# Raw Bass metaformer layer: column attention, batch-normalised recurrence run as speculative segments, and a checked serial fallback

A Trainium2 kernel in raw Bass, reviewed for correctness before it was run.

## The reference

~~~python
import numpy as np
import jax
import jax.numpy as jnp
def _softmax(x, axis=-1):
    return jax.nn.softmax(x, axis=axis)
def _gelu(x):
    return jax.nn.gelu(x, approximate=True)
def _silu(x):
    return jax.nn.silu(x)
def _sigmoid(x):
    return jax.nn.sigmoid(x)
def _layernorm(x, axis=-1, eps=1e-05):
    m = jnp.mean(x, axis=axis, keepdims=True)
    v = jnp.var(x, axis=axis, keepdims=True)
    return (x - m) / jnp.sqrt(v + eps)
def _scatter_add(tgt, idx, src, axis=0):
    return tgt.at[idx].add(src)
def _segment_sum(src, seg, n):
    return jax.ops.segment_sum(src, seg, n)
kernel_name = 'mk_metaformer_d1_conv_nhwc128_r4_95fa12'
def setup_inputs(seed: int=0):
    np.random.seed(seed)
    _w = jnp.asarray
    def _rec_inputs():
        import jax
        import jax.numpy as jnp
        _gk = jax.random.key(seed)
        x = -0.000125 + 0.9999 * jax.random.normal(jax.random.fold_in(_gk, 1), (16, 32, 32, 32), jnp.float32)
        return x
    x = _rec_inputs()
    def _L0_conv_setup():
        import jax, jax.numpy as jnp
        import numpy as np
        N, C, H, W = (16, 32, 32, 32)
        key = jax.random.key(seed)
        ks = jax.random.split(key, 11)
        u = lambda k, shape: jax.random.uniform(k, shape, jnp.float32, 0.1, 0.9)
        return {'x': jax.random.normal(ks[0], (N, C, H, W), jnp.float32), 'Wq': jax.random.normal(ks[1], (C, C), jnp.float32) / np.float32(np.sqrt(C)), 'Wk': jax.random.normal(ks[2], (C, C), jnp.float32) / np.float32(np.sqrt(C)), 'Wv': jax.random.normal(ks[3], (C, C), jnp.float32) / np.float32(np.sqrt(C)), 'rq': u(ks[4], (C, H, H)), 'rk': u(ks[5], (C, H, H)), 'rv': u(ks[6], (C, H, H)), 'Gq': u(ks[7], (1,)), 'Gk': u(ks[8], (1,)), 'Gv1': u(ks[9], (1,)), 'Gv2': u(ks[10], (1,))}
    _L0_conv_all = _L0_conv_setup()
    _L0_conv_in = {k: v for k, v in _L0_conv_all.items() if k in ('Wq', 'Wk', 'Wv', 'rq', 'rk', 'rv', 'Gq', 'Gk', 'Gv1', 'Gv2')}
    del _L0_conv_all
    def _L0_ffn_setup():
        import jax, jax.numpy as jnp
        import numpy as np
        BN_EPS = 1e-05
        key = jax.random.key(seed)
        k1, k2, k3 = jax.random.split(key, 3)
        B, T, I, H = (16, 512, 32, 32)
        x = jax.random.normal(k1, (B, T, I), dtype=jnp.float32)
        W = jax.random.normal(k2, (H, I), dtype=jnp.float32) * (1.0 / np.sqrt(I))
        V = jnp.linalg.qr(jax.random.normal(k3, (H, H), dtype=jnp.float32))[0]
        gamma = jnp.ones((H,), dtype=jnp.float32)
        beta = jnp.zeros((H,), dtype=jnp.float32)
        return {'x': x, 'W': W, 'V': V, 'gamma': gamma, 'beta': beta}
    _L0_ffn_all = _L0_ffn_setup()
    _L0_ffn_in = {k: v for k, v in _L0_ffn_all.items() if k in ('W', 'V', 'gamma', 'beta')}
    del _L0_ffn_all
    return {'x': x, 'L0_conv_Wq': _L0_conv_in['Wq'], 'L0_conv_Wk': _L0_conv_in['Wk'], 'L0_conv_Wv': _L0_conv_in['Wv'], 'L0_conv_rq': _L0_conv_in['rq'], 'L0_conv_rk': _L0_conv_in['rk'], 'L0_conv_rv': _L0_conv_in['rv'], 'L0_conv_Gq': _L0_conv_in['Gq'], 'L0_conv_Gk': _L0_conv_in['Gk'], 'L0_conv_Gv1': _L0_conv_in['Gv1'], 'L0_conv_Gv2': _L0_conv_in['Gv2'], 'L0_ffn_W': _L0_ffn_in['W'], 'L0_ffn_V': _L0_ffn_in['V'], 'L0_ffn_gamma': _L0_ffn_in['gamma'], 'L0_ffn_beta': _L0_ffn_in['beta']}
def reference(x, L0_conv_Wq, L0_conv_Wk, L0_conv_Wv, L0_conv_rq, L0_conv_rk, L0_conv_rv, L0_conv_Gq, L0_conv_Gk, L0_conv_Gv1, L0_conv_Gv2, L0_ffn_W, L0_ffn_V, L0_ffn_gamma, L0_ffn_beta):
    import jax
    import jax.numpy as jnp
    def _L0_conv_ref(x, Wq, Wk, Wv, rq, rk, rv, Gq, Gk, Gv1, Gv2):
        import jax, jax.numpy as jnp
        import numpy as np
        N, C, H, W = (16, 32, 32, 32)
        d = np.float32(np.sqrt(C))
        q = jnp.einsum('oc,ncij->noij', Wq, x)
        k = jnp.einsum('oc,ncij->noij', Wk, x)
        v = jnp.einsum('oc,ncij->noij', Wv, x)
        qk = jnp.einsum('ncij,nchj->nihj', q, k) / d
        qrq = jnp.einsum('ncij,chi->nihj', q, rq) / d
        krk = jnp.einsum('ncij,chi->nihj', k, rk) / d
        weight = jax.nn.softmax(qk + Gq * qrq + Gk * krk, axis=3)
        out = jnp.einsum('nihj,nchj->ncij', weight, Gv1 * v) + jnp.einsum('nihj,chi->ncij', weight, Gv2 * rv)
        return out
    def _L0_ffn_ref(x, W, V, gamma, beta):
        import jax, jax.numpy as jnp
        import numpy as np
        BN_EPS = 1e-05
        B, T, H = (x.shape[0], x.shape[1], W.shape[0])
        Wx = jnp.einsum('bti,hi->bth', x, W)
        flat = Wx.reshape(B * T, H)
        mean = jnp.mean(flat, axis=0)
        var = jnp.var(flat, axis=0)
        Wx = ((flat - mean) * jax.lax.rsqrt(var + BN_EPS) * gamma + beta).reshape(B, T, H)
        Vt = V.T
        def step(yt, wx_t):
            yt = jax.nn.sigmoid(wx_t + yt @ Vt)
            return (yt, yt)
        y0 = jnp.zeros((B, H), dtype=Wx.dtype)
        _, ys = jax.lax.scan(step, y0, jnp.swapaxes(Wx, 0, 1))
        return jnp.swapaxes(ys, 0, 1)
    def _gn(v, G=32, eps=1e-05):
        B_, H_, W_, C_ = v.shape
        g = v.reshape(B_, H_, W_, G, C_ // G)
        m = jnp.mean(g, axis=(1, 2, 4), keepdims=True)
        s = jnp.var(g, axis=(1, 2, 4), keepdims=True)
        return ((g - m) / jnp.sqrt(s + eps)).reshape(v.shape)
    def _ln_c(v, eps=1e-06):
        m = jnp.mean(v, axis=-1, keepdims=True)
        s = jnp.var(v, axis=-1, keepdims=True)
        return (v - m) / jnp.sqrt(s + eps)
    def _ln_t(v, eps=1e-05):
        m = jnp.mean(v, axis=-1, keepdims=True)
        s = jnp.var(v, axis=-1, keepdims=True)
        return (v - m) / jnp.sqrt(s + eps)
    def _to_tokens(v):
        B_, H_, W_, C_ = v.shape
        return v.reshape(B_, H_ * W_, C_)
    def _from_tokens(t, like):
        return t.reshape(like.shape)
    x = x + _L0_conv_ref(_ln_c(x), L0_conv_Wq, L0_conv_Wk, L0_conv_Wv, L0_conv_rq, L0_conv_rk, L0_conv_rv, L0_conv_Gq, L0_conv_Gk, L0_conv_Gv1, L0_conv_Gv2)
    t = _to_tokens(x)
    t = t + _L0_ffn_ref(_ln_t(t), L0_ffn_W, L0_ffn_V, L0_ffn_gamma, L0_ffn_beta)
    x = _from_tokens(t, x)
    return x
_drawn_inputs = setup_inputs
def setup_inputs(seed=0):
    import zlib
    import numpy as np
    out = dict(_drawn_inputs(seed))
    spreads = {'L0_ffn_gamma': (1.0, 0.6), 'L0_ffn_beta': (0.0, 0.456)}
    factors = {'L0_conv_rq': 3.801, 'L0_conv_rk': 6.431}
    for name, (base, spread) in spreads.items():
        noise = np.random.default_rng([zlib.crc32(name.encode()), seed]).standard_normal(out[name].shape)
        drawn = base * np.exp(spread * noise) if base else spread * noise
        out[name] = jnp.asarray(drawn.astype(out[name].dtype))
    for name, factor in factors.items():
        out[name] = (out[name] * factor).astype(out[name].dtype)
    return out
~~~

## The kernel

A first version; none has passed the check yet.

The kernel keeps all sixteen images on chip as 4 groups by 32 channels on the partitions. It runs layer norm, attention with relative terms, a second layer norm, batch norm and the sigmoid recurrence without leaving SBUF. The 1024-step recurrence is cut into 128 segments of 8 tokens that advance together in four streams, after 12 warm-up rounds that use the contraction of the recurrence to forget the wrong start state. The end states of the last warm-up round and of the final round are then compared. A serial pass runs only if they disagree by more than 2^-21.

~~~python
from contextlib import ExitStack
import concourse.bass as bass
from concourse import mybir
P = 128
G = 4
Q = 4
C = 32
COLS = Q * C * C
IMG = C * C
BANK = 512
ROWS = 4
BLOCKS = C // ROWS
STREAMS = 4
SEG = C // STREAMS
GROUPS = SEG // ROWS
WARM = 12
ROUNDS = WARM + SEG
SEGMENTS = C * STREAMS
AGREE = 2.0 ** -21
LN1_EPS = 1e-6
LN2_EPS = 1e-5
BN_EPS = 1e-5
ALU = mybir.AluOpType
ACT = mybir.ActivationFunctionType
F32 = mybir.dt.float32
I32 = mybir.dt.int32
AX_X = mybir.AxisListType.X
def metaformer_kernel(nc, x, Wq, Wk, Wv, rq, rk, rv, Gq, Gk, Gv1, Gv2, W, V, gamma, beta, out):
    d = float(C) ** 0.5
    x_dram = x.rearrange("(q g) c i j -> q (g c) (i j)", g=G)
    out_dram = out.rearrange("(q g) c i j -> (g c) q (i j)", g=G)
    with ExitStack() as ctx:
        def sb(name, shape, dt=F32):
            return ctx.enter_context(nc.sbuf_tensor(name, shape, dt))
        def sem(name):
            return ctx.enter_context(nc.semaphore(name))
        xin = sb("xin", [P, Q, C, C])
        y = sb("y", [P, Q, C, C])
        u_tile = sb("u_tile", [P, COLS])
        yt_tile = sb("yt_tile", [P, COLS])
        bias_tile = sb("bias_tile", [P, COLS])
        att = sb("att", [P, Q, C, C])
        r_tile = sb("r_tile", [P, COLS])
        rv_bd = sb("rv_bd", [P, C, P])
        x2 = sb("x2", [P, Q, C, C])
        x2n = sb("x2n", [P, Q, C, C])
        u = u_tile[:, :].rearrange("p (q h j) -> p q h j", q=Q, h=C)
        tokens = u_tile[:, :].rearrange("p (i q c) -> p i q c", i=C, q=Q)
        y_t = yt_tile[:, :].rearrange("p (q j c) -> p q j c", q=Q, j=C)
        wx = yt_tile[:, :].rearrange("p (i m) -> p i m", i=C)
        rel = bias_tile[:, :].rearrange("p (q i j) -> p q i j", q=Q, i=C)
        states = bias_tile[:, :].rearrange("p (i q c) -> p i q c", i=C, q=Q)
        r_bd = r_tile[:, :].rearrange("p (i m) -> p i m", i=C)
        wsum = r_tile[:, :].rearrange("p (q i j) -> p q i j", q=Q, i=C)
        result = y
        square = sb("square", [P, 2, IMG])
        stat = sb("stat", [P, 3, Q, C])
        soft = sb("soft", [P, 2, Q, C])
        stat2 = sb("stat2", [P, 3, BLOCKS, Q * ROWS])
        back = sb("back", [P, STREAMS, BANK])
        warm = sb("warm", [P, 2, STREAMS, Q, C + 1])
        wsmall = sb("wsmall", [P, 5, C])
        wturned = sb("wturned", [P, 3, C])
        w_bd = sb("w_bd", [P, 3, P])
        m_bd = sb("m_bd", [P, P])
        r_in = sb("r_in", [C, 3, IMG])
        rv_t = sb("rv_t", [C, C, C])
        spread = sb("spread", [C, 3, P])
        gates = sb("gates", [P, 4])
        affine = sb("affine", [P, 2])
        average = sb("average", [P, G, C])
        ones = sb("ones", [P, 1])
        bn = sb("bn", [P, BLOCKS, 6])
        bnv = sb("bnv", [P, 10])
        diff = square[:, :, :].rearrange("p b (k m) -> p (b k) m", k=2)
        agreed = sb("agreed", [P, 1])
        repeat_flag = sb("repeat_flag", [1, 1], I32)
        ps = ctx.enter_context(nc.psum_tensor("ps", [P, 8, BANK], F32))
        names = """x_in w_in r_in_s gates_in affine_in zeros average_set ones_set turned w_spread
        m_product m_set w_set r_product r_set rv_turned rv_product rv_set
        ln_sum ln_mean ln_centred ln_squared ln_sum2 ln_var ln_std ln_rstd y_ready y_turned
        u_product u_half rel_product rel_ready score_product score_sum score_max score_shifted
        score_exp weight_sum weight_recip weights wsum_product wsum_half
        att_product x2_ready t_sum t_mean t_centred t_squared t_sum2 t_var t_std t_rstd t_norm
        t_turned wx_product wx_ready bn_part bn_group bn_zero bn_mean bn_mean_s bn_off bn_spread
        bn_var bn_var_s bn_std bn_rstd bn_scale bn_ms bn_shift
        warm_zero seeded preact state turned_back added stored
        diff_d diff_sq diff_ok agree_sum agree_count flag
        f_marked f_start f_seeded f_preact f_state f_turned f_added""".split()
        S = {n: sem(n) for n in names}
        block = ctx.enter_context(nc.Block())
        def bank(k):
            return ps[:, k, :]
        def half_scores(q, jh):
            return 2 + 2 * (q % 2) + jh
        ATT_BANK = [2, 3, 4, 5]
        WX_BANK = [6, 7, 0, 1]
        def round_row(t):
            return (SEG - WARM % SEG + t) % SEG
        def state_out(t, r):
            if t >= WARM:
                return states[:, SEG * r + round_row(t), :, :]
            return warm[:, (t + SEG - WARM % SEG) // SEG % 2, r, :, 1:C + 1]
        def state_in(t, r):
            if round_row(t) == 0:
                return start_state((t - 1 + SEG - WARM % SEG) // SEG % 2, r)
            return state_out(t - 1, r)
        def start_state(side, r):
            if r == 0:
                return warm[:, side, STREAMS - 1, :, 0:C]
            return warm[:, side, r - 1, :, 1:C + 1]
        FINAL_SIDE = (WARM - 1 + SEG - WARM % SEG) // SEG % 2
        def rec_bank(t, r):
            return 2 * r + round_row(t) // ROWS
        def rec_slot(t, r):
            k = round_row(t) % ROWS
            return ps[:, rec_bank(t, r), P * k:P * (k + 1)]
        @block.sync
        def _(sp):
            for q in range(Q):
                sp.dma_start(xin[:, q, :, :].rearrange("p i j -> p (i j)"), x_dram[q]).then_inc(S["x_in"], 16)
            n = 0
            for h in range(GROUPS):
                for r in range(STREAMS):
                    b = GROUPS * r + h
                    n += 1
                    sp.wait_ge(S["added"], n)
                    sp.dma_start(out_dram[:, :, ROWS * C * b:ROWS * C * (b + 1)],
                                 result[:, :, ROWS * b:ROWS * (b + 1), :].rearrange("p q i j -> p q (i j)")
                                 ).then_inc(S["stored"], 16)
            sp.wait_ge(S["stored"], 16 * BLOCKS)
            sp.wait_ge(S["flag"], 1)
            repeat = sp.value_load(repeat_flag[0:1, 0:1], min_val=0, max_val=1)
            with sp.If(repeat == 1):
                sp.wait_ge(S["f_added"], 1)
                sp.dma_start(out_dram, result[:, :, :, :].rearrange("p q i j -> p q (i j)")).then_inc(S["stored"], 16)
                sp.wait_ge(S["stored"], 16 * (BLOCKS + 1))
        @block.gpsimd
        def _(pool):
            nc.gpsimd.memset(w_bd[:, :, :], 0.0)
            nc.gpsimd.memset(m_bd[:, :], 0.0)
            nc.gpsimd.memset(average[:, :, :], 0.0).then_inc(S["zeros"], 1)
            pool.wait_ge(S["zeros"], 1)
            for k in range(1 - G, G):
                ins = nc.gpsimd.affine_select(out=average[:, :, :], in_=average[:, :, :], compare_op=ALU.not_equal,
                                              fill=1.0 / G, base=C * k, pattern=[[-C, G], [-1, C]],
                                              channel_multiplier=1)
                ins.then_inc(S["average_set"], 1)
                pool.wait_ge(S["average_set"], k + G)
            nc.gpsimd.memset(r_tile[:, :], 0.0).then_inc(S["zeros"], 1)
            nc.gpsimd.memset(rv_bd[:, :, :], 0.0).then_inc(S["zeros"], 1)
            nc.gpsimd.memset(ones[:, :], 1.0).then_inc(S["ones_set"], 1)
            nc.gpsimd.memset(warm[:, :, :, :, :], 0.0).then_inc(S["warm_zero"], 1)
            for q in range(Q):
                pool.wait_ge(S["ln_rstd"], q + 1)
                pool.wait_ge(S["ln_squared"], q + 1)
                nc.gpsimd.tensor_tensor(y[:, q, :, :], y[:, q, :, :],
                                        stat[:, 2, q, :].unsqueeze(2).broadcast_to([P, C, C]),
                                        ALU.mult).then_inc(S["y_ready"], 1)
            for q in range(Q):
                pool.wait_ge(S["score_max"], q + 1)
                nc.gpsimd.tensor_tensor(att[:, q, :, :], att[:, q, :, :],
                                        soft[:, 0, q, :].unsqueeze(2).broadcast_to([P, C, C]),
                                        ALU.subtract).then_inc(S["score_shifted"], 1)
            def centre(b):
                rows = slice(ROWS * b, ROWS * (b + 1))
                pool.wait_ge(S["t_mean"], b + 1)
                nc.gpsimd.tensor_tensor(x2n[:, :, rows, :], x2[:, :, rows, :],
                                        stat2[:, 0, b, :].rearrange("p (q i) -> p q i", q=Q).unsqueeze(3)
                                        .broadcast_to([P, Q, ROWS, C]), ALU.subtract).then_inc(S["t_centred"], 1)
            def scale(b):
                rows = slice(ROWS * b, ROWS * (b + 1))
                pool.wait_ge(S["t_rstd"], b + 1)
                pool.wait_ge(S["t_squared"], b + 1)
                nc.gpsimd.tensor_tensor(x2n[:, :, rows, :], x2n[:, :, rows, :],
                                        stat2[:, 2, b, :].rearrange("p (q i) -> p q i", q=Q).unsqueeze(3)
                                        .broadcast_to([P, Q, ROWS, C]), ALU.mult).then_inc(S["t_norm"], 1)
            for t in range(BLOCKS + 2):
                if t < BLOCKS:
                    centre(t)
                if t >= 2:
                    scale(t - 2)
        @block.scalar
        def _(act):
            small = {0: Wv, 1: W, 2: V, 3: Wk, 4: Wq}
            for k in (3, 4, 0, 1, 2):
                act.dma_start(wsmall[:, k, :], bass.AP(small[k].tensor, 0, [[0, G], [C, C], [1, C]])).then_inc(S["w_in"], 16)
            for k, gate in enumerate((Gq, Gk, Gv1, Gv2)):
                act.dma_start(gates[:, k:k + 1], bass.AP(gate.tensor, 0, [[0, P], [1, 1]])).then_inc(S["gates_in"], 16)
            for k, a in enumerate((rq, rk, rv)):
                act.dma_start(r_in[:, k, :], a.rearrange("c h i -> c (h i)")).then_inc(S["r_in_s"], 16)
            for k, a in enumerate((gamma, beta)):
                act.dma_start(affine[:, k:k + 1], bass.AP(a.tensor, 0, [[0, G], [1, C], [1, 1]])).then_inc(S["affine_in"], 16)
            act.wait_ge(S["m_product"], 1)
            act.wait_ge(S["zeros"], 1)
            for g in range(G):
                p = slice(C * g, C * (g + 1))
                nc.scalar.mul(m_bd[p, p], ps[p, 6, 0:C], 1.0 / d).then_inc(S["m_set"], 1)
            def u_half(q, k):
                act.wait_ge(S["u_product"], 2 * q + k + 1)
                nc.scalar.copy(u_tile[:, IMG * q + BANK * k:IMG * q + BANK * (k + 1)], bank(k)).then_inc(S["u_half"], 1)
            for q in range(Q):
                act.wait_ge(S["ln_centred"], q + 1)
                if q >= 2:
                    act.wait_ge(S["ln_sum2"], q - 1)
                nc.scalar.activation(square[:, q % 2, :], y[:, q, :, :].rearrange("p i j -> p (i j)"),
                                     ACT.Square).then_inc(S["ln_squared"], 1)
                act.wait_ge(S["ln_var"], q + 1)
                nc.scalar.activation(stat[:, 2, q, :], stat[:, 1, q, :], ACT.Sqrt).then_inc(S["ln_std"], 1)
                if q == 0:
                    act.wait_ge(S["r_product"], 1)
                    act.wait_ge(S["zeros"], 2)
                    for g in range(G):
                        p = slice(C * g, C * (g + 1))
                        nc.scalar.copy(r_bd[p, :, p], ps[p, 6:8, :].rearrange("p b (h i) -> p i (b h)", i=C)
                                       ).then_inc(S["r_set"], 1)
                if q == 1:
                    u_half(0, 0)
                    u_half(0, 1)
            act.wait_ge(S["rv_product"], 1)
            act.wait_ge(S["zeros"], 3)
            for g in range(G):
                p = slice(C * g, C * (g + 1))
                nc.scalar.copy(rv_bd[p, :, p], ps[p, 6:8, :].rearrange("p b (i c) -> p (b i) c", c=C)
                               ).then_inc(S["rv_set"], 1)
            for q in range(1, Q):
                u_half(q, 0)
                u_half(q, 1)
            for b in range(BLOCKS):
                act.wait_ge(S["rel_product"], b + 1)
                nc.scalar.copy(rel[:, :, ROWS * b:ROWS * (b + 1), :],
                               bank(6 + b % 2).rearrange("p (i q j) -> p q i j", i=ROWS, q=Q)).then_inc(S["rel_ready"], 1)
            for q in range(Q):
                act.wait_ge(S["score_shifted"], q + 1)
                nc.scalar.activation(att[:, q, :, :].rearrange("p i j -> p (i j)"),
                                     att[:, q, :, :].rearrange("p i j -> p (i j)"), ACT.Exp).then_inc(S["score_exp"], 1)
            for q in range(Q):
                for jh in range(2):
                    act.wait_ge(S["wsum_product"], 2 * q + jh + 1)
                    nc.scalar.copy(wsum[:, q, :, 16 * jh:16 * (jh + 1)],
                                   bank(jh).rearrange("p (j i) -> p i j", i=C)).then_inc(S["wsum_half"], 1)
            def t_square(b):
                act.wait_ge(S["t_centred"], b + 1)
                if b >= 2:
                    act.wait_ge(S["t_sum2"], b - 1)
                nc.scalar.activation(square[:, b % 2, 0:BANK].rearrange("p (q i j) -> p q i j", q=Q, i=ROWS),
                                     x2n[:, :, ROWS * b:ROWS * (b + 1), :], ACT.Square).then_inc(S["t_squared"], 1)
            def t_std(b):
                act.wait_ge(S["t_var"], b + 1)
                nc.scalar.activation(stat2[:, 2, b, :], stat2[:, 1, b, :], ACT.Sqrt).then_inc(S["t_std"], 1)
            def wx_out(b):
                act.wait_ge(S["wx_product"], b + 1)
                nc.scalar.copy(yt_tile[:, BANK * b:BANK * (b + 1)], bank(WX_BANK[b % 4])).then_inc(S["wx_ready"], 1)
            for t in range(BLOCKS + 4):
                if t < BLOCKS:
                    t_square(t)
                if 1 <= t <= BLOCKS:
                    t_std(t - 1)
                if t >= 4:
                    wx_out(t - 4)
            act.wait_ge(S["bn_var_s"], 1)
            nc.scalar.activation(bnv[:, 6:7], bnv[:, 5:6], ACT.Sqrt).then_inc(S["bn_std"], 1)
            for t in range(ROUNDS):
                for r in range(STREAMS):
                    if t == 0:
                        act.wait_ge(S["seeded"], r + 1)
                        act.wait_ge(S["warm_zero"], 1)
                    else:
                        act.wait_ge(S["preact"], STREAMS * (t - 1) + r + 1)
                    nc.scalar.activation(state_out(t, r), rec_slot(t, r).rearrange("p (q c) -> p q c", q=Q),
                                         ACT.Sigmoid).then_inc(S["state"], 1)
            act.wait_ge(S["flag"], 1)
            repeat = act.value_load(repeat_flag[0:1, 0:1], min_val=0, max_val=1)
            with act.If(repeat == 1):
                with act.Fori(0, SEGMENTS - 1) as n:
                    for s in range(SEG):
                        for r in range(STREAMS):
                            act.wait_ge(S["f_preact"], n * (SEG * STREAMS) + (STREAMS * s + r + 1))
                            nc.scalar.activation(states[:, SEG * r + s, :, :],
                                                 rec_slot(WARM + s, r).rearrange("p (q c) -> p q c", q=Q),
                                                 ACT.Sigmoid).then_inc(S["f_state"], 1)
        @block.vector
        def _(dve):
            dve.wait_ge(S["w_in"], 16 * 5)
            dve.wait_ge(S["gates_in"], 16 * 4)
            nc.vector.transpose(wturned[:, :, :], wsmall[:, 0:3, :]).then_inc(S["turned"], 1)
            dve.wait_ge(S["average_set"], 2 * G - 1)
            for k, (src, gate, factor) in enumerate(((wsmall[0:C, 4, :], gates[0:C, 0:1], 1.0 / d),
                                                     (wsmall[0:C, 3, :], gates[0:C, 1:2], 1.0 / d),
                                                     (average[0:C, 0, :], gates[0:C, 3:4], float(G)))):
                nc.vector.tensor_scalar(spread[:, k, :].rearrange("p (g c) -> p g c", g=G),
                                        src.unsqueeze(1).broadcast_to([C, G, C]), gate, factor,
                                        ALU.mult, ALU.mult).then_inc(S["w_spread"], 1)
            dve.wait_ge(S["turned"], 1)
            dve.wait_ge(S["zeros"], 1)
            for g in range(G):
                p = slice(C * g, C * (g + 1))
                nc.vector.tensor_scalar(w_bd[p, 0, p], wturned[p, 0, :], gates[p, 2:3], None,
                                        ALU.mult).then_inc(S["w_set"], 1)
                nc.vector.tensor_copy(w_bd[p, 1:3, p], wturned[p, 1:3, :]).then_inc(S["w_set"], 1)
            dve.wait_ge(S["r_in_s"], 16 * 3)
            nc.vector.transpose(rv_t[:, :, :], r_in[:, 2, :].rearrange("p (h i) -> p i h", h=C)).then_inc(S["rv_turned"], 1)
            def ln_centre(q):
                dve.wait_ge(S["x_in"], 16 * (q + 1))
                nc.vector.tensor_reduce(stat[:, 1, q, :], xin[:, q, :, :], AX_X, ALU.add).then_inc(S["ln_sum"], 1)
                dve.wait_ge(S["ln_sum"], q + 1)
                nc.vector.tensor_scalar(stat[:, 0, q, :], stat[:, 1, q, :], 1.0 / C, None, ALU.mult).then_inc(S["ln_mean"], 1)
                dve.wait_ge(S["ln_mean"], q + 1)
                nc.vector.tensor_tensor(y[:, q, :, :], xin[:, q, :, :],
                                        stat[:, 0, q, :].unsqueeze(2).broadcast_to([P, C, C]),
                                        ALU.subtract).then_inc(S["ln_centred"], 1)
            def ln_var(q):
                dve.wait_ge(S["ln_squared"], q + 1)
                nc.vector.tensor_reduce(stat[:, 0, q, :], square[:, q % 2, :].rearrange("p (i j) -> p i j", i=C),
                                        AX_X, ALU.add).then_inc(S["ln_sum2"], 1)
                dve.wait_ge(S["ln_sum2"], q + 1)
                nc.vector.tensor_scalar(stat[:, 1, q, :], stat[:, 0, q, :], 1.0 / C, LN1_EPS,
                                        ALU.mult, ALU.add).then_inc(S["ln_var"], 1)
            def ln_rstd(q):
                dve.wait_ge(S["ln_std"], q + 1)
                nc.vector.reciprocal(stat[:, 2, q, :], stat[:, 2, q, :]).then_inc(S["ln_rstd"], 1)
            for t in range(Q + 1):
                if t < Q:
                    ln_centre(t)
                if t >= 1:
                    ln_var(t - 1)
                    ln_rstd(t - 1)
            for q in range(Q):
                dve.wait_ge(S["y_ready"], q + 1)
                nc.vector.transpose(y_t[:, q, :, :], y[:, q, :, :].rearrange("p h j -> p j h")).then_inc(S["y_turned"], 1)
            def score_max(q):
                dve.wait_ge(S["score_product"], 2 * q + 2)
                dve.wait_ge(S["rel_ready"], BLOCKS)
                nc.vector.tensor_tensor(att[:, q, :, :],
                                        ps[:, half_scores(q, 0):half_scores(q, 0) + 2, :]
                                        .rearrange("p b (j i) -> p i (b j)", i=C),
                                        rel[:, q, :, :], ALU.add).then_inc(S["score_sum"], 1)
                dve.wait_ge(S["score_sum"], q + 1)
                nc.vector.tensor_reduce(soft[:, 0, q, :], att[:, q, :, :], AX_X, ALU.max).then_inc(S["score_max"], 1)
            def weights(q):
                dve.wait_ge(S["score_exp"], q + 1)
                nc.vector.tensor_reduce(soft[:, 1, q, :], att[:, q, :, :], AX_X, ALU.add).then_inc(S["weight_sum"], 1)
                dve.wait_ge(S["weight_sum"], q + 1)
                nc.vector.reciprocal(soft[:, 1, q, :], soft[:, 1, q, :]).then_inc(S["weight_recip"], 1)
                dve.wait_ge(S["weight_recip"], q + 1)
                nc.vector.tensor_tensor(att[:, q, :, :], att[:, q, :, :],
                                        soft[:, 1, q, :].unsqueeze(2).broadcast_to([P, C, C]),
                                        ALU.mult).then_inc(S["weights"], 1)
            for t in range(Q + 1):
                if t < Q:
                    score_max(t)
                if t >= 1:
                    weights(t - 1)
            def residual(b):
                rows = slice(ROWS * b, ROWS * (b + 1))
                dve.wait_ge(S["att_product"], b + 1)
                nc.vector.tensor_tensor(x2[:, :, rows, :],
                                        bank(ATT_BANK[b % 4]).rearrange("p (q i j) -> p q i j", q=Q, i=ROWS),
                                        xin[:, :, rows, :], ALU.add).then_inc(S["x2_ready"], 1)
                dve.wait_ge(S["x2_ready"], b + 1)
                nc.vector.tensor_reduce(stat2[:, 1, b, :].rearrange("p (q i) -> p q i", q=Q), x2[:, :, rows, :],
                                        AX_X, ALU.add).then_inc(S["t_sum"], 1)
                dve.wait_ge(S["t_sum"], b + 1)
                nc.vector.tensor_scalar(stat2[:, 0, b, :], stat2[:, 1, b, :], 1.0 / C, None, ALU.mult).then_inc(S["t_mean"], 1)
            def t_var(b):
                dve.wait_ge(S["t_squared"], b + 1)
                nc.vector.tensor_reduce(stat2[:, 0, b, :], square[:, b % 2, 0:BANK].rearrange("p (m j) -> p m j", j=C),
                                        AX_X, ALU.add).then_inc(S["t_sum2"], 1)
                dve.wait_ge(S["t_sum2"], b + 1)
                nc.vector.tensor_scalar(stat2[:, 1, b, :], stat2[:, 0, b, :], 1.0 / C, LN2_EPS,
                                        ALU.mult, ALU.add).then_inc(S["t_var"], 1)
            def t_rstd(b):
                dve.wait_ge(S["t_std"], b + 1)
                nc.vector.reciprocal(stat2[:, 2, b, :], stat2[:, 2, b, :]).then_inc(S["t_rstd"], 1)
            def t_turn(b):
                rows = slice(ROWS * b, ROWS * (b + 1))
                dve.wait_ge(S["t_norm"], b + 1)
                nc.vector.transpose(tokens[:, rows, :, :],
                                    x2n[:, :, rows, :].rearrange("p q i j -> p i q j")).then_inc(S["t_turned"], 1)
            def bn_part(b):
                dve.wait_ge(S["wx_ready"], b + 1)
                nc.vector.bn_stats(bn[:, b, :], yt_tile[:, BANK * b:BANK * (b + 1)]).then_inc(S["bn_part"], 1)
            for t in range(BLOCKS + 5):
                if t < BLOCKS:
                    residual(t)
                if 1 <= t <= BLOCKS:
                    t_var(t - 1)
                if 2 <= t <= BLOCKS + 1:
                    t_rstd(t - 2)
                if 3 <= t <= BLOCKS + 2:
                    t_turn(t - 3)
                if t >= 5:
                    bn_part(t - 5)
            gmean, gvar, mean, off, spr, var, std, scl, ms, shift = (bnv[:, k:k + 1] for k in range(10))
            nc.vector.memset(ps[:, 7, 0:2], 0.0).then_inc(S["bn_zero"], 1)
            dve.wait_ge(S["bn_part"], BLOCKS)
            nc.vector.bn_aggr(bnv[:, 0:2], bn[:, :, :]).then_inc(S["bn_group"], 1)
            dve.wait_ge(S["bn_mean"], 1)
            nc.vector.tensor_copy(mean, ps[:, 7, 0:1]).then_inc(S["bn_mean_s"], 1)
            dve.wait_ge(S["bn_mean_s"], 1)
            nc.vector.tensor_tensor(off, gmean, mean, ALU.subtract).then_inc(S["bn_off"], 1)
            dve.wait_ge(S["bn_off"], 1)
            nc.vector.scalar_tensor_tensor(out=spr, in0=off, scalar=off, in1=gvar, op0=ALU.mult,
                                           op1=ALU.add).then_inc(S["bn_spread"], 1)
            dve.wait_ge(S["bn_var"], 1)
            nc.vector.tensor_scalar(var, ps[:, 7, 1:2], BN_EPS, None, ALU.add).then_inc(S["bn_var_s"], 1)
            dve.wait_ge(S["bn_std"], 1)
            dve.wait_ge(S["affine_in"], 32)
            nc.vector.reciprocal(std, std).then_inc(S["bn_rstd"], 1)
            dve.wait_ge(S["bn_rstd"], 1)
            nc.vector.tensor_tensor(scl, std, affine[:, 0:1], ALU.mult).then_inc(S["bn_scale"], 1)
            dve.wait_ge(S["bn_scale"], 1)
            nc.vector.tensor_tensor(ms, mean, scl, ALU.mult).then_inc(S["bn_ms"], 1)
            dve.wait_ge(S["bn_ms"], 1)
            nc.vector.tensor_tensor(shift, affine[:, 1:2], ms, ALU.subtract).then_inc(S["bn_shift"], 1)
            dve.wait_ge(S["bn_shift"], 1)
            def seed(t, r):
                row = SEG * r + round_row(t)
                return nc.vector.tensor_scalar(bank(rec_bank(t, r)), wx[:, row:row + ROWS, :].rearrange("p i m -> p (i m)"),
                                               scl, shift, ALU.mult, ALU.add)
            def turn_back(h, r, done):
                b = GROUPS * r + h
                nc.vector.transpose(back[:, r, :].rearrange("p (q i j) -> p i q j", q=Q, i=ROWS),
                                    states[:, ROWS * b:ROWS * (b + 1), :, :]).then_inc(done, 1)
            def add_back(h, r, done):
                rows = slice(ROWS * (GROUPS * r + h), ROWS * (GROUPS * r + h + 1))
                nc.vector.tensor_tensor(result[:, :, rows, :], back[:, r, :].rearrange("p (q i j) -> p q i j", q=Q, i=ROWS),
                                        x2[:, :, rows, :], ALU.add).then_inc(done, 1)
            nturn = 0
            for n in range(ROUNDS // ROWS + 1):
                if n < ROUNDS // ROWS:
                    for r in range(STREAMS):
                        if n >= 2:
                            dve.wait_ge(S["state"], STREAMS * (ROWS * (n - 1) - 1) + r + 1)
                        seed(ROWS * n, r).then_inc(S["seeded"], 1)
                h = n - 1 - WARM // ROWS
                if h >= 0:
                    for r in range(STREAMS):
                        dve.wait_ge(S["state"], STREAMS * (ROWS * n - 1) + r + 1)
                        if nturn >= STREAMS:
                            dve.wait_ge(S["added"], nturn - STREAMS + 1)
                        nturn += 1
                        turn_back(h, r, S["turned_back"])
                        dve.wait_ge(S["turned_back"], nturn)
                        add_back(h, r, S["added"])
            dve.wait_ge(S["state"], STREAMS * ROUNDS)
            nc.vector.tensor_tensor(diff[:, 0, :].rearrange("p (r q c) -> p r q c", r=STREAMS, q=Q),
                                    states[:, SEG - 1::SEG, :, :], warm[:, FINAL_SIDE, :, :, 1:C + 1],
                                    ALU.subtract).then_inc(S["diff_d"], 1)
            dve.wait_ge(S["diff_d"], 1)
            nc.vector.tensor_tensor(diff[:, 1, :], diff[:, 0, :], diff[:, 0, :], ALU.mult).then_inc(S["diff_sq"], 1)
            dve.wait_ge(S["diff_sq"], 1)
            nc.vector.tensor_scalar(diff[:, 2, :], diff[:, 1, :], AGREE * AGREE, None, ALU.is_le).then_inc(S["diff_ok"], 1)
            dve.wait_ge(S["diff_ok"], 1)
            nc.vector.tensor_reduce(agreed[:, :], diff[:, 2, :], AX_X, ALU.add).then_inc(S["agree_sum"], 1)
            dve.wait_ge(S["agree_count"], 1)
            nc.vector.tensor_scalar(repeat_flag[:, :], ps[0:1, 0, 0:1], float(P * STREAMS * Q * C), None,
                                    ALU.is_lt).then_inc(S["flag"], 1)
            dve.wait_ge(S["flag"], 1)
            repeat = dve.value_load(repeat_flag[0:1, 0:1], min_val=0, max_val=1)
            with dve.If(repeat == 1):
                PASS = SEG * STREAMS
                dve.wait_ge(S["f_marked"], 1)
                with dve.Fori(0, SEGMENTS - 1) as n:
                    dve.wait_ge(S["f_state"], n * PASS)
                    nc.vector.tensor_copy(warm[:, FINAL_SIDE, :, :, 1:C + 1], states[:, SEG - 1::SEG, :, :]).then_inc(S["f_start"], 1)
                    for h in range(GROUPS):
                        for r in range(STREAMS):
                            seed(WARM + ROWS * h, r).then_inc(S["f_seeded"], 1)
                dve.wait_ge(S["f_state"], (SEGMENTS - 1) * PASS)
                dve.wait_ge(S["stored"], 16 * BLOCKS)
                nturn = 0
                for h in range(GROUPS):
                    for r in range(STREAMS):
                        nturn += 1
                        turn_back(h, r, S["f_turned"])
                        dve.wait_ge(S["f_turned"], nturn)
                        add_back(h, r, S["f_turned"])
                        nturn += 1
                        dve.wait_ge(S["f_turned"], nturn)
                nc.vector.tensor_copy(agreed[:, :], diff[:, 0, 0:1]).then_inc(S["f_added"], 1)
        @block.tensor
        def _(pe):
            pe.wait_ge(S["w_in"], 16 * 5)
            for g in range(G):
                p = slice(C * g, C * (g + 1))
                ins = nc.tensor.matmul(ps[p, 6, 0:C], wsmall[p, 3, :], wsmall[p, 4, :], start=True, stop=True)
            ins.then_inc(S["m_product"], 1)
            pe.wait_ge(S["w_spread"], 3)
            pe.wait_ge(S["r_in_s"], 16 * 3)
            pe.wait_ge(S["m_set"], G)
            for k in range(2):
                cols = slice(BANK * k, BANK * (k + 1))
                nc.tensor.matmul(bank(6 + k), spread[:, 0, :], r_in[:, 0, cols], start=True, stop=False)
                ins = nc.tensor.matmul(bank(6 + k), spread[:, 1, :], r_in[:, 1, cols], start=False, stop=True)
            ins.then_inc(S["r_product"], 1)
            def project_u(q):
                for k in range(2):
                    if q >= 1:
                        pe.wait_ge(S["u_half"], 2 * (q - 1) + k + 1)
                    nc.tensor.matmul(bank(k), m_bd[:, :], y[:, q, 16 * k:16 * (k + 1), :].rearrange("p i j -> p (i j)"),
                                     start=True, stop=True).then_inc(S["u_product"], 1)
            def scores(q):
                pe.wait_ge(S["u_half"], 2 * q + 2)
                if q >= 2:
                    pe.wait_ge(S["score_sum"], q - 1)
                for j in range(C):
                    for g in range(G):
                        p = slice(C * g, C * (g + 1))
                        ins = nc.tensor.matmul(ps[p, half_scores(q, j // 16), C * (j % 16):C * (j % 16 + 1)],
                                               u[p, q, :, j], y[p, q, :, j], start=True, stop=True)
                    if j % 16 == 15:
                        ins.then_inc(S["score_product"], 1)
            for q in range(Q):
                pe.wait_ge(S["y_ready"], q + 1)
                project_u(q)
                if q == 0:
                    pe.wait_ge(S["r_set"], G)
                    pe.wait_ge(S["rv_turned"], 1)
                    for k in range(2):
                        ins = nc.tensor.matmul(bank(6 + k), spread[:, 2, :],
                                               rv_t[:, 16 * k:16 * (k + 1), :].rearrange("p i c -> p (i c)"),
                                               start=True, stop=True)
                    ins.then_inc(S["rv_product"], 1)
                    scores(0)
            scores(1)
            pe.wait_ge(S["rv_set"], G)
            for b in range(BLOCKS):
                if b >= 2:
                    pe.wait_ge(S["rel_ready"], b - 1)
                for k in range(ROWS):
                    ins = nc.tensor.matmul(bank(6 + b % 2)[:, P * k:P * (k + 1)], r_bd[:, ROWS * b + k, :],
                                           y[:, :, ROWS * b + k, :], start=True, stop=True)
                ins.then_inc(S["rel_product"], 1)
            scores(2)
            scores(3)
            for q in range(Q):
                pe.wait_ge(S["weights"], q + 1)
                pe.wait_ge(S["y_turned"], q + 1)
                for j in range(C):
                    if j % 16 == 0 and q >= 1:
                        pe.wait_ge(S["wsum_half"], 2 * (q - 1) + j // 16 + 1)
                    for g in range(G):
                        p = slice(C * g, C * (g + 1))
                        ins = nc.tensor.matmul(ps[p, j // 16, C * (j % 16):C * (j % 16 + 1)],
                                               y_t[p, q, j, :], att[p, q, :, j], start=True, stop=True)
                    if j % 16 == 15:
                        ins.then_inc(S["wsum_product"], 1)
            pe.wait_ge(S["wsum_half"], 2 * Q)
            pe.wait_ge(S["w_set"], 2 * G)
            def attention_out(b):
                if b < 4:
                    pe.wait_ge(S["score_sum"], Q)
                else:
                    pe.wait_ge(S["x2_ready"], b - 3)
                rows = bank(ATT_BANK[b % 4]).rearrange("p (q i j) -> p q i j", q=Q, i=ROWS)
                nc.tensor.matmul(rows, w_bd[:, 0, :], wsum[:, :, ROWS * b:ROWS * (b + 1), :], start=True, stop=False)
                for k in range(ROWS):
                    ins = nc.tensor.matmul(rows[:, :, k, :], rv_bd[:, ROWS * b + k, :], att[:, :, ROWS * b + k, :],
                                           start=False, stop=(k == ROWS - 1), skip_group_check=True)
                ins.then_inc(S["att_product"], 1)
            def project_wx(b):
                pe.wait_ge(S["t_turned"], b + 1)
                if b >= 4:
                    pe.wait_ge(S["wx_ready"], b - 3)
                nc.tensor.matmul(bank(WX_BANK[b % 4]), w_bd[:, 1, :], u_tile[:, BANK * b:BANK * (b + 1)],
                                 start=True, stop=True).then_inc(S["wx_product"], 1)
            for t in range(BLOCKS + 4):
                if t < BLOCKS:
                    attention_out(t)
                if t >= 4:
                    project_wx(t - 4)
            pe.wait_ge(S["bn_zero"], 1)
            pe.wait_ge(S["bn_group"], 1)
            avg = average[:, :, :].rearrange("p g c -> p (g c)")
            nc.tensor.matmul(ps[:, 7, 0:1], avg, bnv[:, 0:1], start=False, stop=True,
                             skip_group_check=True).then_inc(S["bn_mean"], 1)
            pe.wait_ge(S["bn_spread"], 1)
            nc.tensor.matmul(ps[:, 7, 1:2], avg, bnv[:, 4:5], start=False, stop=True,
                             skip_group_check=True).then_inc(S["bn_var"], 1)
            for t in range(1, ROUNDS):
                for r in range(STREAMS):
                    if t % ROWS == 0:
                        pe.wait_ge(S["seeded"], STREAMS * (t // ROWS) + r + 1)
                    src = (r - 1) % STREAMS if round_row(t) == 0 else r
                    pe.wait_ge(S["state"], STREAMS * (t - 1) + src + 1)
                    nc.tensor.matmul(rec_slot(t, r), w_bd[:, 2, :], state_in(t, r), start=False, stop=True,
                                     skip_group_check=True).then_inc(S["preact"], 1)
            pe.wait_ge(S["agree_sum"], 1)
            nc.tensor.matmul(ps[0:1, 0, 0:1], agreed[:, :], ones[:, :], start=True, stop=True).then_inc(S["agree_count"], 1)
            pe.wait_ge(S["flag"], 1)
            repeat = pe.value_load(repeat_flag[0:1, 0:1], min_val=0, max_val=1)
            with pe.If(repeat == 1):
                nc.tensor.matmul(bank(0), w_bd[:, 2, :], wx[:, 0:ROWS, :].rearrange("p i m -> p (i m)"),
                                 start=True, stop=True).then_inc(S["f_marked"], 1)
                with pe.Fori(0, SEGMENTS - 1) as n:
                    pe.wait_ge(S["f_start"], n + 1)
                    for s in range(SEG):
                        for r in range(STREAMS):
                            if s % ROWS == 0:
                                pe.wait_ge(S["f_seeded"], n * (GROUPS * STREAMS) + (STREAMS * (s // ROWS) + r + 1))
                            if s > 0:
                                pe.wait_ge(S["f_state"], n * (SEG * STREAMS) + (STREAMS * (s - 1) + r + 1))
                            nc.tensor.matmul(rec_slot(WARM + s, r), w_bd[:, 2, :],
                                             start_state(FINAL_SIDE, r) if s == 0 else states[:, SEG * r + s - 1, :, :],
                                             start=False, stop=True, skip_group_check=True).then_inc(S["f_preact"], 1)
_INS = ["x", "L0_conv_Wq", "L0_conv_Wk", "L0_conv_Wv", "L0_conv_rq", "L0_conv_rk", "L0_conv_rv", "L0_conv_Gq",
        "L0_conv_Gk", "L0_conv_Gv1", "L0_conv_Gv2", "L0_ffn_W", "L0_ffn_V", "L0_ffn_gamma", "L0_ffn_beta"]
_OUTS = [((16, 32, 32, 32), "float32")]
def kernel(**inputs):
    import numpy as _np
    import concourse.bacc as _bacc
    from concourse import mybir as _mybir
    from concourse.bass_utils import run_bass_kernel_spmd as _run
    nc = _bacc.Bacc("TRN2", target_bir_lowering=False, num_devices=1)
    arrays, args = {}, []
    for name in _INS:
        a = _np.ascontiguousarray(inputs[name])
        arrays[f"in_{name}_dram"] = a
        args.append(nc.dram_tensor(f"in_{name}_dram", a.shape, _mybir.dt.from_np(a.dtype), kind="ExternalInput").ap())
    for i, (shape, dtype) in enumerate(_OUTS):
        dt = _mybir.dt.from_np(_np.dtype(dtype))
        args.append(nc.dram_tensor(f"out_{i}_dram", shape, dt, kind="ExternalOutput").ap())
    metaformer_kernel(nc, *args)
    r = _run(nc, [arrays], core_ids=[0])
    got = tuple(r.results[0][f"out_{i}_dram"] for i in range(len(_OUTS)))
    return got[0]
~~~

## The check

The check is the build for the chip, then a run in the instruction-level simulator with its race detector on. The run must end, and the outputs must be finite and agree with the reference within bounds. The ways it can end:

A. it passes
B. a data race: two accesses to the same memory (SBUF, PSUM or DRAM) that nothing orders, a PSUM bank conflict among them
C. a semaphore race: a wait that different increments can meet, or an increment or clear that is not ordered with a wait and can change what the wait sees
D. deadlock or hang: instructions wait on each other for ever, whether the build finds the cycle, the simulator stops, or the run times out
E. NaN or inf turns up in an output or on the way
F. wrong values: finite, but they differ from the reference by more than the check allows
G. a read of memory that was never written or still holds another tile's data, or an access out of bounds
H. the build refuses the kernel: no space, an operand or instruction that the hardware rules do not allow, or a check of the builder such as low-precision accumulation
I. the chip stops the program with an error

## The review, before the run

**Input loads (least trusted).** Four loads go out on the sync queue, all with `.then_inc(S["x_in"], 16)`. DVE consumes them one at a time with `dve.wait_ge(S["x_in"], 16 * (q + 1))`. The Trainium skill's page on DMA says that two DMAs in flight on one semaphore can fill each other's count, so 16 need not mean the first load has landed. Whether this is reported depends on the detector treating one queue's DMAs as ordered. Every other DMA semaphore is waited at its full total: `w_in` 80, `gates_in` 64, `r_in_s` 48, `affine_in` 32, `stored` 128.

**PSUM banks.**
- Banks 0/1 carry u, then wsum, then wx. PE waits `u_half` 8 inside `scores(3)`, and `wsum_half` 8 before attention.
- Banks 2–5 carry scores, then attention. `score_sum` guards the reuse, then `x2_ready` b-3.
- Banks 6/7 carry M, r, rv, rel and wx. `m_set`, `r_set`, `rv_set` and `rel_ready` order them. The last two rel copies reach PE through DVE's `rel_ready` 8 and then `score_sum`.
- The `bn_zero` memset of bank 7 follows DVE's wait on `wx_ready` 8.

**Accumulating onto seeds.** Recurrent matmuls use `start=False` on DVE-written data, so every written-bit must be set. Banks 0, 1, 6 and 7 last saw a full-bank `project_wx` with `start=True`. Banks 2–5 last saw a full-bank attention matmul. Bank 7's later one-column matmuls add onto zero. All safe.

**Recurrence schedule.**
- `round_row(t)` is (4+t)%8. Rounds 0–3 use bank 2r+1, rounds 4–7 use bank 2r, alternating after that.
- A reseed at n≥2 waits for state 4·(4(n-1)-1)+r+1, which is the last ACT read of that bank.
- At row 0, PE waits on the neighbouring stream but writes the other bank of its own pair.
- `warm` sides: round 4 reads side 0 and writes side 1. Round 12 reads side 1 and writes `states`. No side is overwritten while still being read.
- Column 0 of `warm` stays zero, which is the initial state for c=0.
- Counts: `seeded` reaches 20, `state` 80, `preact` 76, `added` 8. Each matches its waits.

**Same-engine hazards.** DVE read-after-write pairs each have a semaphore wait: the sum/mean chains, soft, the bn chain, back/add and diff. Pool's in-place `affine_select` waits on every trip. `ones_set` is never waited, but the `ones` memset precedes `warm_zero` on Pool, which reaches PE through ACT's state.

**Buffers used again.** `u_tile` becomes tokens after `score_product` 8. `yt_tile` becomes wx after `wx_product`, which follows the wsum matmuls on PE. `bias_tile` becomes states, `r_tile` becomes wsum, and y becomes result, each after its last reader. `square` is protected by `ln_sum2`/`t_sum2` at distance 2.

**Deadlock.** The LN pipeline and the attention/LN2/wx pipeline were traced by iteration. Each wait between them names work on the same or an earlier quarter or block on the other engine. No cycle was found.

**Maths.** The M product, relative terms, softmax over j, rv term, token order (c outer, i inner), W and V transposes and grouped variance all match the reference. V is orthogonal and sigmoid' ≤ 0.25. Twelve steps therefore leave at most about 5.7·4^-12 ≈ 3.4e-7, below AGREE ≈ 4.8e-7, plus rounding near 1e-7. The count is exactly 65536, so the flag is 0 and the fallback is skipped.

**Space and build.** SBUF use is about 210.3 kB per partition, against about 208 KiB. It is tight but fits. PSUM is exactly full, and 90 semaphores are used.

Build doubts remain:
- The `[4, 32, 32]` sources go into `[128, 32]` destinations.
- The attention group opens checked and closes under `skip_group_check=True`.
- The untaken loops wait on register expressions.
- Matmul operands start at partition 96; the skill's TensorE page lists that start as allowed.

**Uninitialised reads.** Block-diagonal tiles are zeroed before the diagonal writes. Score banks are written over all 512 columns and four quadrants.

Chances: A 51, B 5, C 23, D 2, E 1, F 3, G 1, H 13, I 1.

Forecast: A

## The result

The version failed with a semaphore race.

~~~text
SemaphoreRace: DVE (I-687) waits for semaphore $100 x_in >= 16, which can be met by SP (I-52) (incremented it to 16) and also by SP (I-55) (incremented it to 64): on hardware the wait may pass after either.
~~~

## The repair

A later version passed the same check. Against the failing version:

~~~diff
--- before.py
+++ after.py
@@ -76,7 +76,7 @@
         agreed = sb("agreed", [P, 1])
         repeat_flag = sb("repeat_flag", [1, 1], I32)
         ps = ctx.enter_context(nc.psum_tensor("ps", [P, 8, BANK], F32))
-        names = """x_in w_in r_in_s gates_in affine_in zeros average_set ones_set turned w_spread
+        names = """x_in0 x_in1 x_in2 x_in3 w_in r_in_s gates_in affine_in zeros average_set ones_set turned w_spread
         m_product m_set w_set r_product r_set rv_turned rv_product rv_set
         ln_sum ln_mean ln_centred ln_squared ln_sum2 ln_var ln_std ln_rstd y_ready y_turned
         u_product u_half rel_product rel_ready score_product score_sum score_max score_shifted
@@ -118,7 +118,7 @@
         @block.sync
         def _(sp):
             for q in range(Q):
-                sp.dma_start(xin[:, q, :, :].rearrange("p i j -> p (i j)"), x_dram[q]).then_inc(S["x_in"], 16)
+                sp.dma_start(xin[:, q, :, :].rearrange("p i j -> p (i j)"), x_dram[q]).then_inc(S[f"x_in{q}"], 16)
             n = 0
             for h in range(GROUPS):
                 for r in range(STREAMS):
@@ -301,7 +301,7 @@
             dve.wait_ge(S["r_in_s"], 16 * 3)
             nc.vector.transpose(rv_t[:, :, :], r_in[:, 2, :].rearrange("p (h i) -> p i h", h=C)).then_inc(S["rv_turned"], 1)
             def ln_centre(q):
-                dve.wait_ge(S["x_in"], 16 * (q + 1))
+                dve.wait_ge(S[f"x_in{q}"], 16)
                 nc.vector.tensor_reduce(stat[:, 1, q, :], xin[:, q, :, :], AX_X, ALU.add).then_inc(S["ln_sum"], 1)
                 dve.wait_ge(S["ln_sum"], q + 1)
                 nc.vector.tensor_scalar(stat[:, 0, q, :], stat[:, 1, q, :], 1.0 / C, None, ALU.mult).then_inc(S["ln_mean"], 1)
@@ -554,10 +554,10 @@
                 else:
                     pe.wait_ge(S["x2_ready"], b - 3)
                 rows = bank(ATT_BANK[b % 4]).rearrange("p (q i j) -> p q i j", q=Q, i=ROWS)
-                nc.tensor.matmul(rows, w_bd[:, 0, :], wsum[:, :, ROWS * b:ROWS * (b + 1), :], start=True, stop=False)
+                nc.tensor.matmul(rows, w_bd[:, 0, :], wsum[:, :, ROWS * b:ROWS * (b + 1), :], start=True, stop=True)
                 for k in range(ROWS):
                     ins = nc.tensor.matmul(rows[:, :, k, :], rv_bd[:, ROWS * b + k, :], att[:, :, ROWS * b + k, :],
-                                           start=False, stop=(k == ROWS - 1), skip_group_check=True)
+                                           start=False, stop=True, skip_group_check=True)
                 ins.then_inc(S["att_product"], 1)
             def project_wx(b):
                 pe.wait_ge(S["t_turned"], b + 1)
~~~

## Which parts matter

Each of these was run through the same check:

- only the part of the repair at lines 557 to 560 (from `nc.tensor.matmul(rows, w_bd[:, 0, :], wsum[:, :, ROWS * b:ROWS * (b + `) of the failing version: failed with a semaphore race, as before

## Why

**The lines.** The sync block issues four loads into four different quarters of `xin`, and all of them raise one semaphore:

`sp.dma_start(xin[:, q, :, :].rearrange("p i j -> p (i j)"), x_dram[q]).then_inc(S["x_in"], 16)`

Nothing in that loop waits between trips, so all four loads can be in flight together. DVE consumes them one at a time in `ln_centre`:

`dve.wait_ge(S["x_in"], 16 * (q + 1))`

The thresholds are 16, 32, 48 and 64. Only the last equals the full total of the four loads.

**From the lines to the message.** The wait for 16 is the trip q = 0. In the tool's accounting the load that raised the count to 16 is the first one, and the load that raised it to 64 is the fourth. The tool says the wait "can be met by SP (I-52) (incremented it to 16) and also by SP (I-55) (incremented it to 64)". Both increments come from one issuing engine, and the detector did not accept that as an order between their completions.

The arithmetic behind it is plain. The Trainium skill's page on DMA says that each DMA engine used by a transfer adds 1 to the semaphore when its share has landed. Each of these loads of 128 rows into 128 partitions uses 16 engines. If four engines have finished their shares of all four loads and the other twelve have finished none, the count is 4 × 4 = 16. The q = 0 wait then passes with three quarters of load 0 missing. The `tensor_reduce` that follows reads `xin[:, q, :, :]`, where the missing rows have not arrived. The waits for 32 and 48 have the same weakness, although the message names only the first.

Nearby semaphores show the contrast. `w_in`, `r_in_s`, `gates_in` and `affine_in` are also shared by several loads, but every wait on them is at the full total (80, 48, 64, 32). `zeros` is waited at partial values, but its increments come from successive compute instructions on Pool. All of these are unchanged in the version that passed.

**The repair.** Three changed places belong together. The name list now holds `x_in0 x_in1 x_in2 x_in3`, the load increments `S[f"x_in{q}"]`, and DVE waits with `dve.wait_ge(S[f"x_in{q}"], 16)`. Each semaphore then receives one load's 16 and nothing else, so the value 16 means that load has landed in full. This cures the fault and does not merely silence the check, and the later loads can still overlap with the layer norm of earlier quarters.

The other change, `stop=True` on the attention matmuls, has nothing to do with this error. Run alone, it failed with the same semaphore race.

**Not settled.** The semaphore split was not run without the `stop` change, so it is open whether the split alone would pass, or whether the original `stop=False` would have raised a second complaint. Nor does the result say whether the failing version's values were right. A single wait for 64 before the first `ln_centre` should also remove the ambiguity, at the cost of overlap (not run).

## On a chip

It can do harm on a chip: DVE may compute means and centred values for a quarter of `xin` while some of its partitions are still unwritten or stale. This rests on the Trainium skill's page on DMA, which reports stale partitions measured on trn2 when two DMAs in flight shared one semaphore. No chip run of this kernel is shown, so how often it would happen here is unknown.

## The review in hindsight

The review named the cause and still chose A. Its first paragraph, headed "Input loads (least trusted)", quotes the increment and the wait and says that "16 need not mean the first load has landed". It gave C 23 against 51 for A.

The sentence "Whether this is reported depends on the detector treating one queue's DMAs as ordered." is true as it stands. What went wrong is the weight given to it: the forecast favoured a detector that takes issue order on the sync queue for completion order. On the chip, the material it had just relied on rules that order out: a DMA finishes on up to 16 engines independently, and DMAs on one queue are not ordered by being on that queue.

The code needed only one more line of arithmetic. Four loads of 16 are in flight with no wait between them, and the thresholds are 16, 32 and 48 below a total of 64, so a partial wait can be filled by later loads. Since the run had the race detector on, a fault worked out that far should have decided the forecast.

The review also marked the way the attention group opens and closes as a build doubt. The repair did change that group's `stop` flags, but the part run shows they were not behind this failure.

## What to carry to other kernels

For every semaphore raised by more than one DMA, compare each wait with the count the semaphore would reach if every DMA that can have been issued by then had completed. A wait below that total does not identify which transfer landed if the transfers can be in flight with no wait between them, even when one queue issued them all. Give each transfer that is consumed separately its own semaphore, or wait for the full total. When a race detector is part of the check, a hazard found by this count is a forecast, not a footnote.
